# A change to a kernel

A Trainium2 kernel in Tile for eight cores. Each change is traced through the code before it is run; then its result is given, and at the end why.

## The inputs

From the reference program:

~~~python
kernel_name = 'mk_seq_preln_d1_jaxref_r4_33fa9e'
~~~

The reference program's inputs, by name, type and shape, before any split over the cores:

~~~text
L0_attn_x: bfloat16 [4, 1024, 256]
L0_attn_Wq: bfloat16 [256, 256]
L0_attn_Wk: bfloat16 [256, 256]
L0_attn_Wv: bfloat16 [256, 512]
L0_attn_Wg: bfloat16 [256, 512]
L0_attn_gk_w1: bfloat16 [256, 16]
L0_attn_gk_w2: bfloat16 [16, 256]
L0_attn_gk_b2: bfloat16 [256]
L0_attn_g_norm_w: bfloat16 [128]
L0_attn_Wo: bfloat16 [512, 256]
L0_ffn_U1: bfloat16 [256, 64]
L0_ffn_V1: bfloat16 [64, 1024]
L0_ffn_b1: bfloat16 [1024]
L0_ffn_U2: bfloat16 [1024, 64]
L0_ffn_V2: bfloat16 [64, 256]
L0_ffn_b2: bfloat16 [256]
~~~

## The kernel

This version passes the check below.

~~~python
import numpy as np
import ml_dtypes
from concourse import mybir, bass
from concourse.libnrt import PhysicalAddress, get_dma_mask_from_physical, logical_to_physical_core_id
BF = mybir.dt.bfloat16
F32 = mybir.dt.float32
AF = mybir.ActivationFunctionType
OP = mybir.AluOpType
ET = mybir.EngineType
I32 = mybir.dt.int32
MAGIC = float(0x5F3759DF)
EPS = 1e-5
def input_shard_spec():
    return {"L0_attn_x": (("core_a", "core_b"), "hbm", None)}
def _consts():
    s = np.arange(128)[:, None]
    t = np.arange(128)[None, :]
    tri = (-1.0 / 16.0) * ((s <= t).astype(np.float32) - (s <= 63))
    causal = (s <= t).astype(np.float32)
    hi = (np.arange(128) > 63) * (-1.0 / 16.0)
    lo = (np.arange(128) <= 63) * (-1.0 / 16.0)
    cols = np.zeros((128, 4, 10), np.float32)
    for j in range(4):
        for c in range(4):
            if j == c:
                cols[:, j, c] += hi
            if j == c + 1:
                cols[:, j, c] += lo
            if j < c:
                cols[:, j, 4 + c] += hi + lo
            if j == c:
                cols[:, j, 4 + c] += lo
    cols[:, :, 8] = cols[:, :, 2] + cols[:, :, 3]
    cols[:, :, 9] = cols[:, :, 1] + cols[:, :, 8]
    return np.concatenate([tri, causal, cols.reshape(128, 40)], axis=1).astype(ml_dtypes.bfloat16)
SEQ = """
v1 T1 z0 v1e xnT1 v0 sp0 z1 v0e* v3 sp1 k1 v3e* tabE v2 pb1 v2e* k0 Ei1 pb0 q0 Ei0 kp1 fgmm E0 q1 kp0 kT1 fg
E1 kT0 g00 kTe1* kTe0 qp0 tabS S0 S1 S2 qg0 L1 amm0 qp1 la1 g10 am00* L2 S3 am01 am00p la2 sg10 amm1 L3 sg00
la3 g11 L4 g01 am10 send sg11 qg1 oA0 am11 sg01 oB0 tabA oA1 oC0 oB1 osb0 sqb0 osa0 oC1 sqa1 osa1 sqa0 osb1
sqb1 pm0 sqa2 osa2 pm1 rr0 osb2 rr1 R0 sqb3 osb3 xid0 sqb2 xid1 og0 R1 sqa3 pm2 og1 rr2 wo0 wo1 st0 xid2 R2
osa3 rs0 pm3 fill1 norm0 rr3 og2 tr0 R3 x2T0* xid3 st1 P0 wo2 og3 PT0 rs1* tabG ph00 st2 ph01 wo3 norm1 rs2*
gelu00 tr1 fill1 x2T1 gelu01 norm2 P1 Q00 st3 PT1 tr2 ph11 x2T2* Q01 rs3* gelu11 P2 ph10 QT0 PT2 V20 norm3 Q11
y0 ph20 gelu10 ph21 tr3 gelu21 Q10 x2T3 gelu20 P3 QT1 Q21 PT3* V21 Q20 y1 ph30 QT2 ph31 gelu30 V22 y2* gelu31
Q30 Q31 fill1 QT3* V23 y3
"""
def _phys(lg, node):
    return logical_to_physical_core_id(lg, node, trn_type="TRN2")
def kernel(tc, ins, outs):
    nc = tc.nc
    x_d, out_d = ins["L0_attn_x"], outs[0]
    W = {k.replace("L0_attn_", "").replace("L0_ffn_", "f_"): v for k, v in ins.items()}
    cm_d = nc.inline_tensor(_consts(), name="cmain")
    V, S, P, T = nc.vector, nc.scalar, nc.gpsimd, nc.tensor
    with tc.tile_pool(name="c", bufs=1) as cp, tc.psum_pool(name="ps", bufs=8) as pp:
        def sb(shape, dt, name):
            return cp.tile(shape, dt, name=name)
        def ps(shape, dt, name):
            return pp.tile(shape, dt, name=name, tag="ps")
        hin = sb([128, 2, 128], BF, "hin")
        every = [sb([128, 8, 256], BF, f"every{q}") for q in range(4)]
        scr = sb([128, 512], BF, "scr")
        V.memset(scr[:], 0.0)
        V.memset(hin[:], 0.0)
        xt = [sb([128, 2, 256], BF, f"x{h}") for h in range(2)]
        xv = x_d[:, :, :].rearrange("b (h c p) f -> h p (b c) f", h=2, p=128)
        nc.sync.dma_start(out=xt[0][:], in_=xv[0])
        nc.scalar.dma_start(out=xt[1][:], in_=xv[1])
        identt = sb([128, 128], BF, "ident")
        P.memset(identt[:], 0.0)
        P.affine_select(out=identt[:], in_=identt[:], compare_op=OP.not_equal, fill=1.0, base=0, pattern=[[-1, 128]], channel_multiplier=1)
        ident = identt[:]
        cm = sb([128, 296], BF, "cm")
        tri, causal = cm[:, 0:128], cm[:, 128:256]
        cols = cm[:, 256:296].rearrange("p (j e) -> p j e", j=4)
        def kload(key, n, k, eng):
            t = sb([128, k, n], BF, "w_" + key)
            eng.dma_start(out=t[:], in_=W[key][:, :].rearrange("(a p) n -> p a n", p=128))
            return t
        w1 = kload("gk_w1", 16, 2, nc.gpsimd)
        w2 = sb([16, 256], BF, "w2")
        nc.gpsimd.dma_start(out=w2[:], in_=W["gk_w2"][:, :])
        b2g = sb([1, 256], BF, "b2g")
        nc.sync.dma_start(out=b2g[:], in_=W["gk_b2"][:].rearrange("(o n) -> o n", o=1))
        wv = kload("Wv", 512, 2, nc.sync)
        wk = kload("Wk", 256, 2, nc.sync)
        nc.sync.dma_start(out=cm[:], in_=cm_d[:, :])
        wq = kload("Wq", 256, 2, nc.sync)
        wg = kload("Wg", 512, 2, nc.sync)
        wo0 = kload("Wo", 256, 4, nc.sync)
        gw = sb([128, 1], BF, "gw")
        nc.sync.dma_start(out=gw[:], in_=W["g_norm_w"][:].rearrange("(p o) -> p o", o=1))
        u1 = sb([128, 2, 128], BF, "u1")
        V.memset(u1[:], 0.0)
        v1b = sb([128, 1024], BF, "v1b")
        V.memset(v1b[64:128, :], 0.0)
        u2 = sb([128, 8, 128], BF, "u2")
        V.memset(u2[:], 0.0)
        v2 = sb([128, 256], BF, "v2")
        V.memset(v2[64:128, :], 0.0)
        nc.sync.dma_start(out=u1[:, :, 0:64], in_=W["f_U1"][:, :].rearrange("(a p) n -> p a n", p=128))
        nc.sync.dma_start(out=v1b[0:64, :], in_=W["f_V1"][:, :])
        nc.sync.dma_start(out=v1b[64:65, :], in_=W["f_b1"][:].rearrange("(o n) -> o n", o=1))
        nc.sync.dma_start(out=u2[:, :, 0:64], in_=W["f_U2"][:, :].rearrange("(a p) n -> p a n", p=128))
        nc.sync.dma_start(out=v2[0:64, :], in_=W["f_V2"][:, :])
        nc.sync.dma_start(out=v2[64:65, :], in_=W["f_b2"][:].rearrange("(o n) -> o n", o=1))
        ones = sb([1, 128], BF, "ones")
        P.memset(ones[:], 1.0)
        mhalf = sb([128, 2], F32, "mhalf")
        P.memset(mhalf[:], -0.5)
        lneight = sb([128, 1], F32, "lneight")
        P.memset(lneight[:], float(np.log(0.125)))
        epst = sb([128, 1], F32, "epst")
        P.memset(epst[:], EPS)
        o128 = sb([128, 1], BF, "o128")
        P.memset(o128[:], 1.0 / 128.0)
        dum = sb([1, 2], F32, "dum")
        P.memset(dum[:], 1.0)
        dumo = sb([1, 2], F32, "dumo")
        asb = [[sb([128, 2, 2, 128], BF, f"asb{h}{r}") for r in range(2)] for h in range(2)]
        def lateP():
            for h in range(2):
                for r in range(2):
                    P.memset(asb[h][r][:], 0.0)
        wo = sb([128, 4, 256], BF, "wo")
        def table(f):
            S.activation(dumo[:], dum[:], f)
        def stats(src, nm):
            st = sb([128, 2, 6], F32, f"st{nm}")
            mv = sb([128, 2, 2], F32, f"mv{nm}")
            for c in range(2):
                V.bn_stats(st[:, c, :], src[:, c, :])
            for c in range(2):
                V.bn_aggr(mv[:, c, :], st[:, c, :])
            return mv
        def rstd(mv, nm, pool):
            rs = sb([128, 2], F32, f"rs{nm}")
            if pool:
                ve = sb([128, 2], F32, f"ve{nm}")
                P.tensor_scalar(ve[:], mv[:, :, 1], EPS, None, OP.add)
                P.tensor_tensor(rs[:], ve[:], mhalf[:], OP.pow)
            else:
                S.activation(rs[:], mv[:, :, 1], AF.Abs_reciprocal_sqrt, bias=epst[:, 0:1])
            return rs
        def norm(src, mv, rs, nm):
            xn = sb([128, 2, 256], BF, f"xn{nm}")
            for c in range(2):
                V.tensor_scalar(xn[:, c, :], src[:, c, :], mv[:, c, 0:1], rs[:, c:c + 1], OP.subtract, OP.mult)
            return xn
        def transp(xn, nm):
            pt = ps([128, 2, 256], BF, f"pt{nm}")
            for c in range(2):
                for k in range(2):
                    T.transpose(pt[:, k, c * 128:(c + 1) * 128], xn[:, c, k * 128:(k + 1) * 128], ident)
            return pt
        xnT = sb([128, 2, 512], BF, "xnT")
        n = [sb([128, 2, 256], BF, f"n{h}") for h in range(2)]
        with tc.collective(replica_groups=[list(range(8))], shared_outs=[hin[:]] + [e[:] for e in every], sems=5) as cc, tc.manual_schedule():
            table(AF.Abs_reciprocal_sqrt)
            warm = ps([128, 512], F32, "warm")
            def fill(k):
                for _ in range(k):
                    T.matmul(warm[:], scr[:, 0:128], scr[:], start=True, stop=True)
            fill(6)
            st = [sb([128, 2, 6], F32, f"sta{h}") for h in range(2)]
            mva = [sb([128, 2, 2], F32, f"mva{h}") for h in range(2)]
            xna = [sb([128, 2, 256], BF, f"xna{h}") for h in range(2)]
            rsa = {}
            def bst(h, c):
                V.bn_stats(st[h][:, c, :], xt[h][:, c, :])
            def agg(h):
                for c in range(2):
                    V.bn_aggr(mva[h][:, c, :], st[h][:, c, :])
            def nrm(h):
                for c in range(2):
                    V.tensor_scalar(xna[h][:, c, :], xt[h][:, c, :], mva[h][:, c, 0:1], rsa[h][:, c:c + 1], OP.subtract, OP.mult)
            pw1 = ps([16, 2, 128], BF, "pw1")
            for k in range(2):
                T.transpose(pw1[:, k, :], w1[:, k, :], ident)
            w1T = sb([16, 2, 128], BF, "w1T")
            S.copy(w1T[:], pw1[:])
            fill(1)
            pw12 = ps([128, 2, 256], F32, "pw12")
            for k in range(2):
                T.matmul(pw12[:, k, :], w1T[:, k, :], w2[:], start=True, stop=True)
            w12 = sb([128, 2, 256], BF, "w12")
            pzs = [ps([128, 2, 256], F32, f"pz{hf}") for hf in range(2)]
            bst(0, 0)
            bst(0, 1)
            agg(0)
            rsa[0] = rstd(mva[0], "a0", False)
            S.copy(w12[:], pw12[:])
            bst(1, 0)
            nrm(0)
            bst(1, 1)
            agg(1)
            rsa[1] = rstd(mva[1], "a1", False)
            table(AF.Softplus)
            ptA = transp(xna[0], "a0")
            V.tensor_copy(xnT[:, :, 0:256], ptA[:])
            nrm(1)
            for hf in range(2):
                T.matmul(pzs[hf][:], ones[:], b2g[:].unsqueeze(1).to_broadcast([1, 2, 256]), start=True, stop=False, skip_group_check=True)
            fill(1)
            lateP()
            P.tensor_scalar(wo[:], wo0[:], gw[:, 0:1], 1.0, OP.mult, OP.mult)
            def zmm(hf):
                for c in range(2):
                    cs = slice(hf * 256 + c * 128, hf * 256 + c * 128 + 128)
                    for k in range(2):
                        T.matmul(pzs[hf][:, c, :], xnT[:, k, cs], w12[:, k, :], start=False, stop=(k == 1), skip_group_check=True)
            def sp(hf):
                S.activation(n[hf][:], pzs[hf][:], AF.Softplus, scale=-1.0)
            vs = [sb([128, 512], BF, f"vtok{c}") for c in range(4)]
            pv, pk, pb, pq, pg, pkT = {}, {}, {}, {}, {}, {}
            fgp = []
            def vmm(c):
                pv[c] = ps([128, 512], F32, f"pv{c}")
                for k in range(2):
                    T.matmul(pv[c][:], xnT[:, k, c * 128:(c + 1) * 128], wv[:, k, :], start=(k == 0), stop=(k == 1))
            def vev(c, eng):
                (S.copy if eng == "ACT" else V.tensor_copy)(vs[c][:], pv[c][:])
            def proj(dst, w, hf, nm):
                dst[hf] = ps([128, 2, 256], F32, f"{nm}{hf}")
                for i in range(2):
                    for k in range(2):
                        T.matmul(dst[hf][:, i, :], w[:, k, i * 128:i * 128 + 128], xnT[:, k, hf * 256:hf * 256 + 256], start=(k == 0), stop=(k == 1))
            def pbmm(hf):
                pb[hf] = ps([128, 2, 256], F32, f"pb{hf}")
                for i in range(2):
                    for c in range(2):
                        T.matmul(pb[hf][:, i, c * 128:(c + 1) * 128], n[hf][:, c, i * 128:i * 128 + 128], tri, start=True, stop=True)
            def fgmm():
                fgp.append(ps([128, 2, 10], F32, "fgp"))
                for i in range(2):
                    for c in range(4):
                        T.matmul(fgp[0][:, i, :], n[c // 2][:, c % 2, i * 128:i * 128 + 128], cols[:, c, :], start=(c == 0), stop=(c == 3))
            Ei = [sb([128, 2, 256], F32, f"Ei{i}") for i in range(2)]
            E = [sb([128, 2, 256], F32, f"E{i}") for i in range(2)]
            kp = [sb([128, 2, 256], BF, f"kp{i}") for i in range(2)]
            qp = [sb([128, 2, 256], BF, f"qp{i}") for i in range(2)]
            qg = [sb([128, 2, 256], BF, f"qg{i}") for i in range(2)]
            kT = [sb([128, 2, 2, 128], BF, f"kT{i}") for i in range(2)]
            fg = sb([128, 2, 10], F32, "fg")
            sg = [[sb([128, 2, 256], BF, f"sg{h}{par}") for par in range(2)] for h in range(2)]
            def kTmm(hf):
                pkT[hf] = ps([128, 2, 2, 128], BF, f"pkT{hf}")
                for i in range(2):
                    for c in range(2):
                        T.transpose(pkT[hf][:, c, i, :], kp[hf][:, i, c * 128:(c + 1) * 128], ident)
            pS = {}
            def Smm(c):
                if c % 2 == 0:
                    pS[c // 2] = ps([128, 2, 2, 128], F32, f"pS{c // 2}")
                for i in range(2):
                    for par in range(2):
                        h = 2 * i + par
                        T.matmul(pS[c // 2][par * 64:par * 64 + 64, c % 2, i, :], kT[c // 2][:, c % 2, i, par * 64:par * 64 + 64],
                                 vs[c][:, h * 128:(h + 1) * 128], start=(c % 2 == 0 and i == 0), stop=False, skip_group_check=True)
            L = [None] + [sb([128, 2, 128], BF, f"L{c}") for c in range(1, 5)]
            def lacc(c):
                T.matmul(pS[c // 2][:, c % 2], ident, L[c][:], start=False, stop=True, skip_group_check=True)
            def lmul(c):
                V.tensor_tensor(L[c + 1][:], pS[c // 2][:, c % 2], fg[:, :, c:c + 1].to_broadcast([128, 2, 128]), OP.mult)
            def sendL():
                for arm in tc.SwitchCoreId([ET.Pool], n=128):
                    lg, node = arm.logical, arm.node_id_4
                    r = lg % 8
                    me = arm.pa.phys
                    if r % 2 == 0:
                        dst = _phys(lg + 1, node)
                        pa = PhysicalAddress.from_phys(dst)
                        cc.remote_dma(hin[:], L[4][:], remote_sem=cc.sems[4], pid=pa.pnc, routing_id=pa.rid,
                                      dma_engine_mask=get_dma_mask_from_physical(me, dst))
                    else:
                        m = get_dma_mask_from_physical(_phys(lg - 1, node), me)
                        cc.wait_entry_barrier(synchronizes=[hin[:]])
                        cc.wait_inc(cc.sems[4], bin(m).count("1"), acquire=[hin[:]])
            def qgstep(hf):
                v4 = lambda t: t[:].rearrange("p r (c t) -> p r c t", c=2)
                P.tensor_tensor(v4(qg[hf]), v4(qp[hf]), fg[:, :, 4 + 2 * hf:6 + 2 * hf].unsqueeze(3).to_broadcast([128, 2, 2, 128]), OP.mult)
            def gmm(hf, par):
                pg[hf, par] = ps([128, 2, 256], F32, f"pg{hf}{par}")
                for i in range(2):
                    h = 2 * i + par
                    for k in range(2):
                        T.matmul(pg[hf, par][:, i, :], wg[:, k, h * 128:(h + 1) * 128], xnT[:, k, hf * 256:hf * 256 + 256], start=(k == 0), stop=(k == 1))
            cmask = causal.bitcast(mybir.dt.uint16)
            pA = {}
            def aview(t):
                return t[:].rearrange("p c r t -> p (c r) t")
            def amm(hf):
                pa_ = [ps([128, 2, 2, 128], F32, f"pA{hf}{par}") for par in range(2)]
                for c in range(2):
                    cs = slice(c * 128, (c + 1) * 128)
                    for pr_ in range(2):
                        for par in range(2):
                            rr = slice(par * 64, par * 64 + 64)
                            T.matmul(pa_[par][:, c, pr_, :], kp[hf][rr, pr_, cs], qp[hf][rr, pr_, cs], start=True, stop=True)
                for par in range(2):
                    pA[hf, par] = pa_[par]
            def amask(hf, par):
                V.copy_predicated(aview(asb[hf][par]), cmask.unsqueeze(1).to_broadcast([128, 4, 128]), aview(pA[hf, par]))
            arw = {}
            def araw(hf, par):
                t = arw[hf, par] = sb([128, 2, 2, 128], BF, f"araw{hf}{par}")
                S.copy(t[:], pA[hf, par][:])
            def apool(hf, par):
                t = arw[hf, par]
                P.tensor_tensor(aview(asb[hf][par]), aview(t), causal.unsqueeze(1).to_broadcast([128, 4, 128]), OP.mult)
            O = {}
            def oA(hf):
                O[hf] = [ps([128, 2, 2, 128], F32, f"O{hf}{par}") for par in range(2)]
                for par in range(2):
                    for c in range(2):
                        for pr_ in range(2):
                            h = 2 * pr_ + par
                            T.matmul(O[hf][par][:, pr_, c, :], vs[2 * hf + c][:, h * 128:(h + 1) * 128], asb[hf][par][:, c, pr_, :],
                                     start=(c == 0 and pr_ == 0), stop=False, skip_group_check=True)
            def oB(hf):
                for c in range(2):
                    g = 2 * hf + c
                    if g:
                        for pr_ in range(2):
                            for par in range(2):
                                rr = slice(par * 64, par * 64 + 64)
                                T.matmul(O[hf][par][:, pr_, c, :], L[g][rr, pr_, :], qp[hf][rr, pr_, c * 128:(c + 1) * 128],
                                         start=False, stop=False, skip_group_check=True)
            def oC(hf):
                for pr_ in range(2):
                    for par in range(2):
                        rr = slice(par * 64, par * 64 + 64)
                        T.matmul(O[hf][par][:, pr_], hin[rr, pr_, :], qg[hf][rr, pr_, :],
                                 start=False, stop=True, skip_group_check=True)
            def send(q, y):
                ov = out_d[:, :, :].rearrange("b (h q p) f -> q p (b h) f", h=2, q=4, p=128)[q]
                for arm in tc.SwitchCoreId([ET.Pool, ET.SP], n=128):
                    lg, node = arm.logical, arm.node_id_4
                    r = lg % 8
                    me = arm.pa.phys
                    if r:
                        dst = _phys(lg - r, node)
                        pa = PhysicalAddress.from_phys(dst)
                        cc.remote_dma(every[q][:, r], y[:], remote_sem=cc.sems[q], pid=pa.pnc, routing_id=pa.rid,
                                      dma_engine_mask=get_dma_mask_from_physical(me, dst))
                    else:
                        tot = sum(bin(get_dma_mask_from_physical(_phys(lg + s, node), me)).count("1") for s in range(1, 8))
                        nc.sync.dma_start(out=ov[:, 0], in_=y[:])
                        cc.wait_entry_barrier(synchronizes=[every[q][:]])
                        cc.wait_inc(cc.sems[q], tot, acquire=[every[q][:]])
                        nc.sync.dma_start(out=ov[:, 1:8], in_=every[q][:, 1:8])
            sqt = [sb([128, 2, 2, 128], BF, f"sq{c}") for c in range(4)]
            ost = [sb([128, 2, 2, 128], BF, f"os{c}") for c in range(4)]
            rrt = [sb([128, 2, 2], BF, f"rr{c}") for c in range(4)]
            ogt = [sb([128, 2, 2, 128], BF, f"og{c}") for c in range(4)]
            st = [sb([128, 6], F32, f"stf{c}") for c in range(4)]
            mv = [sb([128, 2], F32, f"mvf{c}") for c in range(4)]
            ve = [sb([128, 1], F32, f"vef{c}") for c in range(4)]
            rs = [sb([128, 1], F32, f"rsf{c}") for c in range(4)]
            xn = [sb([128, 256], BF, f"xnf{c}") for c in range(4)]
            x2T = [sb([128, 2, 128], BF, f"x2T{c}") for c in range(4)]
            PT = [sb([128, 128], BF, f"PT{c}") for c in range(4)]
            hh = [sb([128, 8, 128], BF, f"hh{c}") for c in range(4)]
            QT = [sb([128, 128], BF, f"QT{c}") for c in range(4)]
            yt = [sb([128, 256], BF, f"y{c}") for c in range(4)]
            for c in range(4):
                for t in (PT[c], QT[c]):
                    P.memset(t[64:128, :], 0.0)
                    P.memset(t[64:65, :], 1.0)
            pm, R, pw, pt2, pP, ph, pQ = ({} for _ in range(7))
            f2 = lambda t: t.rearrange("p a r t -> p (a r t)")
            def sq(c, par):
                S.activation(sqt[c][:, par], O[c // 2][par][:, :, c % 2, :], AF.Square)
            def os(c, par):
                V.tensor_tensor(ost[c][:, par], O[c // 2][par][:, :, c % 2, :], sg[c // 2][par][:, :, (c % 2) * 128:(c % 2) * 128 + 128], OP.mult)
            def pmstep(c):
                pm[c] = ps([128, 2, 2], F32, f"pm{c}")
                for par in range(2):
                    for pr_ in range(2):
                        T.matmul(pm[c][:, par, pr_:pr_ + 1], sqt[c][:, par, pr_, :], o128[:], start=True, stop=True)
            def rrstep(c):
                S.activation(rrt[c][:], pm[c][:], AF.Abs_reciprocal_sqrt, bias=epst[:, 0:1])
            def Rstep(c):
                R[c] = ps([128, 2, 2, 128], F32, f"R{c}")
                for par in range(2):
                    for pr_ in range(2):
                        T.matmul(R[c][:, par, pr_, :], rrt[c][:, par, pr_:pr_ + 1].to_broadcast([128, 128]), ident, start=True, stop=True)
            def ogstep(c):
                V.tensor_tensor(f2(ogt[c][:]), f2(ost[c][:]), f2(R[c][:]), OP.mult)
            def xid(c):
                pw_ = ps([128, 512], F32, f"pw{c}")
                pw[c] = pw_[:, 0:256]
                pP[c] = pw_[:, 256:384]
                pQ[c] = pw_[:, 384:512]
                T.matmul(pw[c], ident, xt[c // 2][:, c % 2, :], start=True, stop=False, skip_group_check=True)
            def wostep(c):
                for h in range(4):
                    T.matmul(pw[c], ogt[c][:, h % 2, h // 2, :], wo[:, h, :], start=False, stop=(h == 3), skip_group_check=True)
            def stats2(c):
                V.bn_stats(st[c][:], pw[c])
                V.bn_aggr(mv[c][:], st[c][:])
            def rs2(c, ch):
                if not ch:
                    S.activation(rs[c][:], mv[c][:, 1:2], AF.Abs_reciprocal_sqrt, bias=epst[:, 0:1])
                else:
                    P.tensor_scalar(ve[c][:], mv[c][:, 1:2], EPS, None, OP.add)
                    P.tensor_tensor(rs[c][:], ve[c][:], mhalf[:, 0:1], OP.pow)
            def norm2(c):
                V.tensor_scalar(xn[c][:], pw[c], mv[c][:, 0:1], rs[c][:, 0:1], OP.subtract, OP.mult)
            def tr2(c):
                pt2[c] = ps([128, 2, 128], BF, f"pt2{c}")
                for k in range(2):
                    T.transpose(pt2[c][:, k, :], xn[c][:, k * 128:(k + 1) * 128], ident)
            def x2Tstep(c, ch):
                (S.copy if ch else V.tensor_copy)(x2T[c][:], pt2[c][:])
            def Pstep(c):
                for k in range(2):
                    T.matmul(pP[c], u1[:, k, :], x2T[c][:, k, :], start=False, stop=(k == 1), skip_group_check=True)
            def PTstep(c, ch):
                (V.tensor_copy if ch else S.copy)(PT[c][0:64, :], pP[c][0:64, :])
            def phstep(c, a):
                ph[c, a] = ps([128, 4, 128], F32, f"ph{c}{a}")
                for e in range(4):
                    j = 4 * a + e
                    T.matmul(ph[c, a][:, e, :], v1b[:, j * 128:(j + 1) * 128], PT[c][:], start=True, stop=True)
            def gelu(c, a):
                S.activation(hh[c][:, 4 * a:4 * a + 4, :], ph[c, a][:], AF.Gelu_apprx_tanh)
            def Qstep(c, a):
                for e in range(4):
                    j = 4 * a + e
                    T.matmul(pQ[c], u2[:, j, :], hh[c][:, j, :], start=False, stop=(j > 5), skip_group_check=True)
            def QTstep(c, ch):
                (S.copy if ch else V.tensor_copy)(QT[c][0:64, :], pQ[c][0:64, :])
            def V2step(c):
                T.matmul(pw[c], QT[c][:], v2[:], start=False, stop=True, skip_group_check=True)
            def ystep(c, ch):
                (V.tensor_copy if ch else S.copy)(yt[c][:], pw[c])
                send(c, yt[c])
            def T1step():
                pkT["a1"] = transp(xna[1], "a1")
            F = {"T1": lambda ch: T1step(), "xnT1": lambda ch: V.tensor_copy(xnT[:, :, 256:512], pkT["a1"][:]), "tabE": lambda ch: table(AF.Exp), "tabS": lambda ch: table(AF.Silu),
                 "tabA": lambda ch: table(AF.Abs_reciprocal_sqrt), "tabG": lambda ch: table(AF.Gelu_apprx_tanh),
                 "fgmm": lambda ch: fgmm(), "fg": lambda ch: S.activation(fg[:], fgp[0][:], AF.Exp),
                 "send": lambda ch: sendL()}
            for h in range(2):
                F[f"z{h}"] = lambda ch, h=h: zmm(h)
                F[f"sp{h}"] = lambda ch, h=h: sp(h)
                F[f"k{h}"] = lambda ch, h=h: proj(pk, wk, h, "pk")
                F[f"q{h}"] = lambda ch, h=h: proj(pq, wq, h, "pq")
                F[f"pb{h}"] = lambda ch, h=h: pbmm(h)
                F[f"Ei{h}"] = lambda ch, h=h: S.activation(Ei[h][:], pb[h][:], AF.Exp, scale=-1.0)
                F[f"E{h}"] = lambda ch, h=h: S.activation(E[h][:], pb[h][:], AF.Exp, bias=lneight[:, 0:1])
                F[f"kp{h}"] = lambda ch, h=h: V.tensor_tensor(kp[h][:], pk[h][:], Ei[h][:], OP.mult)
                F[f"qp{h}"] = lambda ch, h=h: V.tensor_tensor(qp[h][:], pq[h][:], E[h][:], OP.mult)
                F[f"kT{h}"] = lambda ch, h=h: kTmm(h)
                F[f"kTe{h}"] = lambda ch, h=h: (S.copy if ch else V.tensor_copy)(kT[h][:], pkT[h][:])
                F[f"amm{h}"] = lambda ch, h=h: amm(h)
                F[f"qg{h}"] = lambda ch, h=h: qgstep(h)
                F[f"oA{h}"] = lambda ch, h=h: oA(h)
                F[f"oB{h}"] = lambda ch, h=h: oB(h)
                F[f"oC{h}"] = lambda ch, h=h: oC(h)
                for par in range(2):
                    F[f"am{h}{par}"] = lambda ch, h=h, par=par: araw(h, par) if ch else amask(h, par)
                    F[f"am{h}{par}p"] = lambda ch, h=h, par=par: apool(h, par)
                    F[f"g{h}{par}"] = lambda ch, h=h, par=par: gmm(h, par)
                    F[f"sg{h}{par}"] = lambda ch, h=h, par=par: S.activation(sg[h][par][:], pg[h, par][:], AF.Silu)
            for c in range(4):
                F[f"v{c}"] = lambda ch, c=c: vmm(c)
                F[f"v{c}e"] = lambda ch, c=c: vev(c, "DVE" if ch else "ACT")
                F[f"S{c}"] = lambda ch, c=c: Smm(c)
                F[f"la{c}"] = lambda ch, c=c: lacc(c)
                F[f"L{c + 1}"] = lambda ch, c=c: lmul(c)
                F[f"sqa{c}"] = lambda ch, c=c: sq(c, 0)
                F[f"sqb{c}"] = lambda ch, c=c: sq(c, 1)
                F[f"osa{c}"] = lambda ch, c=c: os(c, 1)
                F[f"osb{c}"] = lambda ch, c=c: os(c, 0)
                F[f"pm{c}"] = lambda ch, c=c: pmstep(c)
                F[f"rr{c}"] = lambda ch, c=c: rrstep(c)
                F[f"R{c}"] = lambda ch, c=c: Rstep(c)
                F[f"xid{c}"] = lambda ch, c=c: xid(c)
                F[f"og{c}"] = lambda ch, c=c: ogstep(c)
                F[f"wo{c}"] = lambda ch, c=c: wostep(c)
                F[f"st{c}"] = lambda ch, c=c: stats2(c)
                F[f"rs{c}"] = lambda ch, c=c: rs2(c, ch)
                F[f"norm{c}"] = lambda ch, c=c: norm2(c)
                F[f"tr{c}"] = lambda ch, c=c: tr2(c)
                F[f"x2T{c}"] = lambda ch, c=c: x2Tstep(c, ch)
                F[f"P{c}"] = lambda ch, c=c: Pstep(c)
                F[f"PT{c}"] = lambda ch, c=c: PTstep(c, ch)
                for a in range(2):
                    F[f"ph{c}{a}"] = lambda ch, c=c, a=a: phstep(c, a)
                    F[f"gelu{c}{a}"] = lambda ch, c=c, a=a: gelu(c, a)
                    F[f"Q{c}{a}"] = lambda ch, c=c, a=a: Qstep(c, a)
                F[f"QT{c}"] = lambda ch, c=c: QTstep(c, ch)
                F[f"V2{c}"] = lambda ch, c=c: V2step(c)
                F[f"y{c}"] = lambda ch, c=c: ystep(c, ch)
            for w in SEQ.split():
                if w.startswith("fill"):
                    fill(int(w[4:]))
                else:
                    F[w.rstrip("*")](1 if w.endswith("*") else 0)
~~~

## The check

Each version is built for the chip and then run in the instruction-level simulator with its race detector on. The run must end, and the outputs must be finite and agree with the reference within bounds. A version can fail by a data race, a semaphore race, a deadlock, NaN or inf, wrong values, a read of memory that it has not written, or a refusal by the build. The simulator fills memory that was never written with NaN and refuses most reads of bytes that still belong to an earlier tile. Tile gives a tile its slot at its first write; tiles of one tag take their slots in the order in which the code first writes them, while other ready work may be reordered; a deadlock over slots is found when the kernel is built.

## Change 1, to the kernel above

~~~diff
--- before.py
+++ after.py
@@ -76,9 +76,9 @@
             t = sb([128, k, n], BF, "w_" + key)
             eng.dma_start(out=t[:], in_=W[key][:, :].rearrange("(a p) n -> p a n", p=128))
             return t
-        w1 = kload("gk_w1", 16, 2, nc.gpsimd)
+        w1 = kload("gk_w1", 16, 2, nc.sync)
         w2 = sb([16, 256], BF, "w2")
-        nc.gpsimd.dma_start(out=w2[:], in_=W["gk_w2"][:, :])
+        nc.sync.dma_start(out=w2[:], in_=W["gk_w2"][:, :])
         b2g = sb([1, 256], BF, "b2g")
         nc.sync.dma_start(out=b2g[:], in_=W["gk_b2"][:].rearrange("(o n) -> o n", o=1))
         wv = kload("Wv", 512, 2, nc.sync)
@@ -177,7 +177,7 @@
             for k in range(2):
                 T.transpose(pw1[:, k, :], w1[:, k, :], ident)
             w1T = sb([16, 2, 128], BF, "w1T")
-            S.copy(w1T[:], pw1[:])
+            nma = sb([128, 2], F32, "nma")
             fill(1)
             pw12 = ps([128, 2, 256], F32, "pw12")
             for k in range(2):
@@ -188,19 +188,22 @@
             bst(0, 1)
             agg(0)
             rsa[0] = rstd(mva[0], "a0", False)
-            S.copy(w12[:], pw12[:])
             bst(1, 0)
-            nrm(0)
+            V.scalar_tensor_tensor(nma[:], mva[0][:, :, 0], -1.0, rsa[0][:], OP.mult, OP.mult)
             bst(1, 1)
             agg(1)
+            S.copy(w1T[:], pw1[:])
+            S.activation(xna[0][:, 0, :], xt[0][:, 0, :], AF.Identity, bias=nma[:, 0:1], scale=rsa[0][:, 0:1])
+            S.activation(xna[0][:, 1, :], xt[0][:, 1, :], AF.Identity, bias=nma[:, 1:2], scale=rsa[0][:, 1:2])
             rsa[1] = rstd(mva[1], "a1", False)
+            S.copy(w12[:], pw12[:])
             table(AF.Softplus)
+            fill(1)
             ptA = transp(xna[0], "a0")
+            nrm(1)
             V.tensor_copy(xnT[:, :, 0:256], ptA[:])
-            nrm(1)
             for hf in range(2):
                 T.matmul(pzs[hf][:], ones[:], b2g[:].unsqueeze(1).to_broadcast([1, 2, 256]), start=True, stop=False, skip_group_check=True)
-            fill(1)
             lateP()
             P.tensor_scalar(wo[:], wo0[:], gw[:, 0:1], 1.0, OP.mult, OP.mult)
             def zmm(hf):
~~~

### Trace

1. The diff, in order.
 - Hunk 1: the loads of `w1` ([128,2,16] BF) and `w2` ([16,256] BF) move from the Pool queue to the SP queue.
 - Hunk 2: `S.copy(w1T[:], pw1[:])` is removed from its place after the transposes, and `nma` ([128,2] F32) is allocated there.
 - Hunk 3: the early `S.copy(w12[:], pw12[:])` and `nrm(0)` go. `V.scalar_tensor_tensor(nma...)`, the copy of `w1T`, two `S.activation(xna[0]...)` and the later copy of `w12` come in.
 - Hunk 3 also moves `fill(1)` ahead of `transp(xna[0], "a0")`, and puts `nrm(1)` before the `xnT` copy.

2. Loads. `eng.dma_start(out=t[:], ...)` still writes `w1`, and `nc.sync.dma_start(out=w2[:], ...)` writes `w2`. Both are plain BF to BF copies, which the Trainium skill's DMA page allows on the SP queue. Their readers are `T.transpose(pw1[:, k, :], w1[:, k, :], ident)` and the `pw12` matmuls. Both come later in the text, so the tracked dependencies wait on completion. Closed.

3. `w1T`: who writes it before its first read? The order of the new text is:
 - `T.transpose(pw1[:, k, :], w1[:, k, :], ident)` for k=0,1;
 - `w1T = sb([16, 2, 128], BF, "w1T")`, which only declares the tile;
 - `nma = sb(...)`, `fill(1)`, `pw12 = ps(...)`;
 - `T.matmul(pw12[:, k, :], w1T[:, k, :], w2[:], start=True, stop=True)` for k=0,1;
 - `w12`, `pzs`, `bst(0, 0)`, `bst(0, 1)`, `agg(0)`, `rstd`, `bst(1, 0)`, `nma`, `bst(1, 1)`, `agg(1)`;
 - `S.copy(w1T[:], pw1[:])`.
 
 Four lines at old 184 to 187 lie between the hunks and are unchanged. They include the matmul line and `w12 = sb(...)`, so the matmul has not moved down with the copy.

4. Could another writer fill `w1T`? The name occurs only in the declaration, the matmul and the copy. No memset touches it, unlike `hin`, `u1`, `v1b` or `scr`. For k=0 the stationary operand is `w1T[:, 0, :]`, 16 partitions by 128 columns, and for k=1 it is `w1T[:, 1, :]`. Neither has a byte written.

5. Could the dependency tracking place the copy first? Dependencies come from access history in traced order. At the matmul the history of `w1T` holds no write, so no read-after-write edge exists. The later copy gets a write-after-read edge, which forces it after the matmuls. The block is also under `tc.manual_schedule()`. So the read comes before the write on every schedule. The slot is likewise given at the first write, which is later still. The pool has `bufs=1` and the tile has its own name, so no older contents make the read valid.

6. Downstream: unwritten SBUF is NaN in the simulator. Were no read refused, the matmuls would put NaN in `pw12`, `S.copy(w12[:], pw12[:])` would carry it to `w12`, and `zmm` into `pzs`. That would be a consequence of step 3, met later than the read itself.

7. A possible cycle: does the matmul wait on the copy? It has no edge from it. The copy waits on PE for `pw1` and `w1T`, and PE reaches the matmuls after `w2` lands. No loop of waits shows in the printed lines.

8. `nma`: `V.scalar_tensor_tensor(nma[:], mva[0][:, :, 0], -1.0, rsa[0][:], OP.mult, OP.mult)` gives -mean*rstd in [128,2]. Both SBUF inputs start at partition 0, so the quadrant warning does not apply. `agg(0)` and `rstd` write the inputs first. Closed.

9. `xna[0]`: the activation computes func(scale*in+bias), that is x*rstd - mean*rstd, equal to the old `nrm(0)`. Bias and scale are [128,1] F32 operands, which ScalarE takes per partition. Both halves are written before `transp(xna[0], "a0")`. Closed.

10. PSUM tag "ps": `warm`, `pw1`, `pw12`, `pta0`, `pz0`, `pz1` make six first writes against `bufs=8`. The longer life of `pw1` and `pw12` does not exhaust the slots. `pw12` is read by the `w12` copy before `zmm` needs `w12`.

11. `nrm(1)` before the `xnT` copy reads `mva[1]` and `rsa[1]`, both already written, and touches neither `ptA` nor `xnT`. Closed.

12. Weighing: the one fault is the `pw12` matmul reading `w1T` before its only writer, certain on every schedule. The NaN in `pw12` ranks behind it as its effect. The forecast is a refusal at the read of unwritten memory.

Verdict before the run: it reads memory that it has not written, or goes out of bounds (chance of passing: 2 in 100).

### Result

The version read memory that it had not written, or went out of bounds.

~~~text
concourse.bass_interp.WorkerFailure: Worker process crashed during simulation: 1 (exit code 1), 2 (exit code 1), 3 (exit code 1), 4 (exit code 1), 5 (exit code 1), 6 (exit code 1), 7 (exit code 1), 8 (exit code 1)
Worker 1 raised RuntimeError: Attempt to read data for sbuf tensor w1T_194 (id: 50) accessed memory that's uninitialized
(The other workers' errors are in this exception's `raised`, and on stderr.)
~~~

## Trying a fix

Step 3 found it: the `pw12` matmuls precede `S.copy(w1T[:], pw1[:])`, the tile's only writer. The message's `w1T_194` (id: 50) is that tile, refused in worker 1. The repair moves the matmuls behind the delayed copy, keeping the change's ScalarE order.

~~~diff
--- before.py
+++ after.py
@@ -181,6 +181,4 @@
             fill(1)
             pw12 = ps([128, 2, 256], F32, "pw12")
-            for k in range(2):
-                T.matmul(pw12[:, k, :], w1T[:, k, :], w2[:], start=True, stop=True)
             w12 = sb([128, 2, 256], BF, "w12")
             pzs = [ps([128, 2, 256], F32, f"pz{hf}") for hf in range(2)]
@@ -194,4 +192,6 @@
             agg(1)
             S.copy(w1T[:], pw1[:])
+            for k in range(2):
+                T.matmul(pw12[:, k, :], w1T[:, k, :], w2[:], start=True, stop=True)
             S.activation(xna[0][:, 0, :], xt[0][:, 0, :], AF.Identity, bias=nma[:, 0:1], scale=rsa[0][:, 0:1])
             S.activation(xna[0][:, 1, :], xt[0][:, 1, :], AF.Identity, bias=nma[:, 1:2], scale=rsa[0][:, 1:2])
~~~

The copy now writes `w1T` before both matmuls, and they fill `pw12` before the copy to `w12`. TensorE waits for ScalarE there, while ScalarE's copy needs only the earlier transposes, so no cycle appears. PSUM first writes keep their order: `warm`, `pw1`, `pw12`, `pta0`, `pz0`, `pz1`. The remaining risk is a fault in the new `nma` or Identity lines that the first stop hid; it looks small. Chance of passing: 93 in 100.

The patched version passed the check.

The pass confirms that nothing else in change 1 fails the check, so the small risk that the forecast left to `nma` and the Identity lines did not come true; a chip run was not made. The patch cures the fault and adds no order beyond what the data needs. It gives up only the early place of the `pw12` matmuls. Directly before `S.copy(w12[:], pw12[:])` would also do in the printed order, untested.

## Why change 1 failed

The rule that decides the case is in the stated check: a matmul's read of SBUF never written is refused. A read waits only for writes that stand before it in the code, so a writer placed later can only be ordered after it. Before the change the copy stood ahead of the matmuls and gave them that wait.

A chip would be harmed too (not run): the matmuls would multiply `w2` by whatever those SBUF bytes held, and `w12`, the gate projection in `zmm` and all that follows would be built on it.

The trace in hindsight. The verdict before the run was right. Step 3 decided it, by listing the new order and seeing that the matmul line stayed between the hunks; steps 4 and 5 closed the ways out, another writer and a reordering. The result settles step 6's ranking: the refused read is met before any NaN. The pass of the patched version, which keeps the SP loads, `nma`, the two activations and the moved `nrm(1)`, agrees in the simulator with steps 2, 8, 9 and 11. No step rested on left-out lines.

To carry over. When a change moves an instruction that writes a tile later in the code, find every reader of that tile, also in the unchanged lines between hunks, and check that each still comes after the writes of the bytes that it reads.
